# A change to a kernel

A Trainium2 kernel in raw Bass for eight cores. Each change is traced through the code before it is run; then its result is given, and at the end why.

## The inputs

From the reference program:

~~~python
kernel_name = 'mk_conv_seq_d4_conv_nhwc256_r4_e3513c'
~~~

The reference program's inputs, by name, type and shape, before any split over the cores:

~~~text
x: float32 [8, 56, 56, 64]
L0_conv_w_theta: float32 [64, 32]
L0_conv_b_theta: float32 [32]
L0_conv_w_phi: float32 [64, 32]
L0_conv_b_phi: float32 [32]
L0_conv_w_g: float32 [64, 32]
L0_conv_b_g: float32 [32]
L0_conv_w_out: float32 [32, 64]
L0_conv_b_out: float32 [64]
L1_conv_Wq: float32 [64, 64]
L1_conv_Wk: float32 [64, 64]
L1_conv_Wv1: float32 [64, 64]
L1_conv_Wv2: float32 [64, 64]
L1_conv_Wo: float32 [64, 64]
L1_conv_W1: float32 [64, 128]
L1_conv_b1: float32 [128]
L1_conv_W2: float32 [128, 64]
L1_conv_b2: float32 [64]
L1_conv_g_agg: float32 [64]
L1_conv_be_agg: float32 [64]
L1_conv_g_out: float32 [64]
L1_conv_be_out: float32 [64]
L2_conv_wqkv1: float32 [384, 64]
L2_conv_a1: float32 [1, 16]
L2_conv_g1: float32 [64]
L2_conv_b1: float32 [64]
L2_conv_wqkv2: float32 [384, 64]
L2_conv_a2: float32 [1, 16]
L2_conv_g2: float32 [64]
L2_conv_b2: float32 [64]
L2_conv_wqkv3: float32 [384, 64]
L2_conv_a3: float32 [1, 16]
L2_conv_g3: float32 [64]
L2_conv_b3: float32 [64]
L2_conv_wqkv4: float32 [384, 64]
L2_conv_a4: float32 [1, 16]
L2_conv_g4: float32 [64]
L2_conv_b4: float32 [64]
L2_conv_proj_w: float32 [64, 320]
L2_conv_proj_b: float32 [64]
L2_conv_gp: float32 [64]
L2_conv_bp: float32 [64]
L2_conv_edge_skel: int32 [2, 49]
L2_conv_edge_cay: int32 [2, 120]
L3_conv_w1: float32 [2, 8, 8, 8]
L3_conv_b1: float32 [2, 8, 8]
L3_conv_w2: float32 [2, 8, 8, 8]
L3_conv_b2: float32 [2, 8, 8]
~~~

## The kernel

This version passes the check below. Parts that the changes do not touch are left out, as marked.

~~~python
from contextlib import ExitStack
import numpy as np
import concourse.bass as bass
from concourse import mybir
F32 = mybir.dt.float32
BF16 = mybir.dt.bfloat16
ALU = mybir.AluOpType
ACT = mybir.ActivationFunctionType
AX = mybir.AxisListType
CORES = 8
B, H, W, C = 1, 56, 56, 64
N = H * W
P = 128
def on_chip(nc, ctx, signals, stage):
    def buffer(name, shape, dt=F32):
        return ctx.enter_context(nc.sbuf_tensor(f"{stage}_{name}", shape, dt))
    def semaphore(name):
        return signals.enter_context(nc.semaphore(f"{stage}_{name}"))
    return buffer, semaphore, ctx.enter_context(nc.psum_tensor(f"{stage}_banks", [P, 8, 512], F32))
def shifted(ap, offset, dims):
    return bass.AP(ap.tensor, ap.offset + offset, [list(ap.ap[0])] + [list(d) for d in dims])
def wait_for(engine, signal, value):
    if value > 0:
        engine.wait_ge(signal, value)
X_FIRST = 8
X_PARTS = (2, 4)
def load_rows(queue, dst, x, first, rest):
    ROW, NT = 64, H // 2
# ... lines 29 to 35 left out
def nonlocal_stage(nc, signals, x, w_theta, b_theta, w_phi, b_phi, w_g, b_g, w_out, b_out, identity, ident, tokens, later):
    D = w_theta.shape[1]
    A = D + 1
    TT = 2 * W
    NT = N // TT
    ROW = 64
    NQ = 8 * W
    QC = N // NQ
    PER = NQ // TT
    KT = [P] * (N // P) + [N % P]
    NK = len(KT)
    PAIRS = (NK + 1) // 2
    UNITS = QC * PAIRS
    G = 15
# ... lines 50 to 73 left out
    OWNER = {"T": "act", "P": "act", "G": "act", "A": "dve", "R": "act", "Y": "dve"}
# ... lines 75 to 82 left out
    with ExitStack() as ctx:
        sb, sem, ps = on_chip(nc, ctx, signals, "nl")
# ... lines 85 to 100 left out
        ident_in, w_in, wg_in, wo_in = sem("ident_in"), sem("w_in"), sem("wg_in"), sem("wo_in")
        cleared, ones_made, made, ident_b_made, warm_ready = sem("cleared"), sem("ones_made"), sem("made"), sem("ident_b_made"), sem("warm_ready")
        x_first, x_rest = sem("x_first"), sem("x_rest")
        side_mm, act_out, dve_out = sem("side_mm"), sem("act_out"), sem("dve_out")
        nmax_step, nmax_ready = sem("nmax_step"), sem("nmax_ready")
        score_mm, probs_ready, pv_done = sem("score_mm"), sem("probs_ready"), sem("pv_done")
        y_ready, rec_ready, out_ready = sem("y_ready"), sem("rec_ready"), sem("out_ready")
        out_of = {"act": act_out, "dve": dve_out}
        block = ctx.enter_context(nc.Block())
# ... lines 110 to 113 left out
        def _(sp):
            load_rows(sp, x_in, x, x_first, x_rest)
            load_later(sp)
        @block.tensor
        def _(pe):
            on_bank = {}
            def free(bank):
                if bank in on_bank:
                    e, count = emptied(on_bank[bank])
                    pe.wait_ge(out_of[e], count)
# ... lines 124 to 212 left out
            at = len(early)
# ... lines 214 to 227 left out
        def _(act):
            act.dma_start(ident[:, :], identity).then_inc(ident_in, 16)
            for t, w, v in ((w4[THETA], w_theta, b_theta), (w4[PHI], w_phi, b_phi)):
                act.dma_start(t[0:C, :, :], w.unsqueeze(1).broadcast_to([C, 4, D])).then_inc(w_in, 16)
                act.dma_start(t[C:C + 1, :, :], v.unsqueeze(0).unsqueeze(0).broadcast_to([1, 4, D])).then_inc(w_in, 16)
            act.wait_ge(cleared, 2)
            act.dma_start(wg[0:C, 0:D], w_g).then_inc(wg_in, 16)
            act.dma_start(wg[C:C + 1, 0:D], b_g.unsqueeze(0)).then_inc(wg_in, 16)
            for r in (0, 64):
                act.dma_start(wo[r:r + D, 0:C], w_out).then_inc(wo_in, 16)
                act.dma_start(wo[r + D:r + A, 0:C], b_out.unsqueeze(0)).then_inc(wo_in, 16)
            act.preload_act_table_set("natural_log_exp_and_others")
            def side_job(n):
# ... lines 241 to 252 left out
                if what == "G" and m == 0:
                    act.activation(g[:, 0:G, :], bank[:, 0:G * A].rearrange("p (m a) -> p m a", a=A), ACT.Copy).then_inc(act_out, 1)
                if what == "G" and m == 1:
                    act.activation(g[:, G:NK - 1, :], bank[:, 0:(NK - 1 - G) * A].rearrange("p (m a) -> p m a", a=A), ACT.Copy)
                    act.activation(g[0:KT[-1], NK - 1, :], bank[0:KT[-1], (NK - 1 - G) * A:(NK - G) * A], ACT.Copy).then_inc(act_out, 1)
            for n in range(len(early)):
                side_job(n)
            at = len(early)
            for n in range(UNITS + 1):
                if n < UNITS:
                    c, u = n // PAIRS, n % PAIRS
                    for m in pair(u):
# ... lines 265 to 268 left out
                        act.activation(probs[0:KT[m], i % 4, :], ps[0:KT[m], S_BANKS[i % 3], 0:NQ], ACT.Exp).then_inc(probs_ready, 1)
                if n:
                    for _ in beside[n - 1]:
                        side_job(at)
                        at += 1
            for _ in beside[UNITS]:
                side_job(at)
                at += 1
        @block.vector
        def _(dve):
# ... lines 279 to 285 left out
            dve.memset(wg[C:C + 1, D:A], 1.0).then_inc(made, 1)
            dve.memset(wo[D:A, C:C + 1], 1.0).then_inc(made, 1)
            dve.memset(wo[64 + D:64 + A, C:C + 1], 1.0).then_inc(made, 1)
            dve.wait_ge(ident_in, 16)
            dve.tensor_copy(ident_b[:, :], ident[:, :]).then_inc(ident_b_made, 1)
            def side_job(n):
                what, m = JOBS[n]
                if what == "A":
# ... lines 294 to 301 left out
            def maxima(c):
# ... lines 303 to 305 left out
                for n in range(PIECES):
                    dve.wait_ge(nmax_step, c * STEPS + 2 * n + 1)
                    ins = dve.tensor_copy(nmax_cols[:, :, :, n], rest.unsqueeze(2).broadcast_to([TT, PER, 2]))
                    if n == PIECES - 1:
                        ins.then_inc(nmax_ready, 1)
                        break
                    ins.then_inc(nmax_step, 1)
                    dve.wait_ge(nmax_step, c * STEPS + 2 * n + 2)
                    dve.tensor_tensor(left[:, n, :], rest, nmax_cols[:, :, 0, n], ALU.subtract).then_inc(nmax_step, 1)
                    rest = left[:, n, :]
            def sums_out(c):
                dve.wait_ge(pv_done, (c + 1) * PAIRS)
                for r in (0, 64):
                    ins = dve.tensor_copy(y[r:r + A, c % 2, :, 0:W], ps[r:r + A, 6 + c % 2, 0:NQ].rearrange("p (r w) -> p r w", w=W))
                ins.then_inc(y_ready, 1)
            def tokens_out(c, n):
# ... lines 322 to 326 left out
                dve.tensor_tensor(o[:, ts, :], pt[:, :, 0:C], rec[:, ts].unsqueeze(2).broadcast_to([P, PER, C]), ALU.mult).then_inc(dve_out, 1)
# ... lines 328 to 331 left out
            at = len(early)
            for n in range(UNITS + 1):
# ... lines 334 to 337 left out
                for _ in beside[n]:
                    side_job(at)
                    at += 1
        @block.gpsimd
        def _(pool):
            pool.memset(xT[C:C + 1, :], 1.0).then_inc(ones_made, 1)
            pool.wait_ge(ones_made, 1)
            clear_later(pool)
def triangle_stage(nc, signals, tokens, turned_or_nodes, k):
    HEADS, DK = 8, 8
    HH = HEADS // 2
    ROW = 64
    TT = 2 * ROW
    NT = H // 2
    CH = 8 * W
    NC = N // CH
    JP = 64
    PAD = JP * W
    GR = 4
    IIS = H // GR
    UI = 8
    NU = H // UI
    WB = 3
    SC = IIS * W
# ... lines 362 to 369 stand in the diff
    TL = 4
    NTL = W // TL
    TURNS = [[], [0], [1], [2, 3], [4, 5]] + [[tl] for tl in range(6, NTL)] + [[]]
    SUM_BANK, V2_BANK = 5, 7
    V_BANKS, S_BANKS = (0, 1, 6, 7), (2, 3, 4, 5)
    FIRST_T_BANKS = (0, 1, 4, 5)
    GROUPS = H // 4
    EPS = 1e-5
    T2 = NT // 2
    HALVES = [slice(0, T2), slice(T2, NT)]
    GT = T2 // 2
    FT = [(t, min(t + 4, h.stop)) for h in HALVES for t in range(h.start, h.stop, 4)]
    FT_HALF = len(FT) // 2
    K_BY = ["dve" if c % 2 == 0 else "act" for c in range(NC)]
    ident, smask, wk, wq, wv, wo, w1, w2, b1c, rows, ones = (k[n] for n in ("ident", "smask", "wk", "wq", "wv", "wo", "w1", "w2", "b1c", "rows", "ones"))
    with ExitStack() as ctx:
        sb, sem, ps = on_chip(nc, ctx, signals, "tri")
        x_t = tokens
        third = turned_or_nodes
        xT = third[:, :]
        S = sb("S", [P, HH, JP, W])
# ... lines 391 to 397 stand in the diff
        qT = v1s_[:, DK + V1S:DK + V1S + PAD]
        v1p, v2s = sb("v1p", [P, H, HH * DK]), sb("v2s", [P, HH, DK, W])
        stat = sb("stat", [P, 4, NT])
        km = area[:, 0:HH * N].rearrange("p (h n) -> p h n", h=HH)
        wv_ = area[:, 2 * TURNED:2 * TURNED + WB * WV].rearrange("p (b i d l) -> p b i d l", b=WB, i=UI, d=DH)
# ... lines 403 to 416 stand in the diff
        pads_cleared, v1s_cleared, woz_made = sem("pads_cleared"), sem("v1s_cleared"), sem("woz_made")
        prep_mm, prep_act, prep_dve, x_twice = sem("prep_mm"), sem("prep_act"), sem("prep_dve"), sem("x_twice")
        max_mm, max_out, max_step, less_ready = sem("max_mm"), sem("max_out"), sem("max_step"), sem("less_ready")
        s_mm, exp_done = sem("s_mm"), sem("exp_done")
        t_mm, t_act, t_dve, v1s_done = sem("t_mm"), sem("t_act"), sem("t_dve"), sem("v1s_done")
        dve_unit, pool_unit, used, v2_ready = sem("dve_unit"), sem("pool_unit"), sem("used"), sem("v2_ready")
        sum_mm, log_done, guessed, newton, rsum_done, half_done = (sem(n) for n in ("sum_mm", "log_done", "guessed", "newton", "rsum_done", "half_done"))
        wo_mm, wo_out, y_mm, ln = sem("wo_mm"), sem("wo_out"), sem("y_mm"), sem("ln")
# ... lines 425 to 430 stand in the diff
        for c in range(NC):
            PREP += [("K", c), ("Q", c)] + [("V", c // 2 - 1)] * (c % 2 == 0 and c > 0)
        FIRST_V = len(PREP)
        PREP += [("V", c) for c in range(3, NC)]
        BESIDE = {("max", 4): 3, ("max", 9): 4, ("exp", 4): 5, ("exp", 9): 6}
        PREP_BANK = [(V_BANKS + S_BANKS)[n % 8] if n < FIRST_V else V_BANKS[(n - FIRST_V) % 4] for n in range(len(PREP))]
        PREP_BY = {"T": lambda c: "act", "K": lambda c: K_BY[c], "Q": lambda c: "act" if K_BY[c] == "dve" else "dve", "V": lambda c: "act"}
        PREP_AT = {job: n for n, job in enumerate(PREP)}
# ... lines 439 to 442 left out
        ALL_V = sum(PREP_BY[w](c) == "act" for w, c in PREP)
        def turned_by(p, tl):
            return "dve" if p == 0 and tl % 2 else "act"
        t_by = {"act": t_act, "dve": t_dve}
        def taken_turns(p, tl, e):
            return sum(turned_by(q, t) == e for q in range(p + 1) for t in range(NTL if q < p else tl + 1))
        def t_bank(p, tl):
            return FIRST_T_BANKS[tl % 4] if p == 0 else tl % 2
# ... lines 451 to 459 stand in the diff
        def buffer_before(p, u):
            e, count = made_units(p, u)
            depth = WB if e == "dve" else POOL_WB
            return [q * UNITS + v + 1 for q in range(HH) for v in range(UNITS) if made_units(q, v) == (e, count - depth)]
        def s_bank(t, b):
# ... lines 465 to 470 stand in the diff
                e, count = prepared(n)
                pe.wait_ge(prep_by[e], count)
            on_bank = {}
            def prepare(n):
                what, c = PREP[n]
                if PREP_BANK[n] in on_bank:
                    emptied(on_bank[PREP_BANK[n]])
                on_bank[PREP_BANK[n]] = n
# ... lines 479 to 489 left out
                if what == "V":
                    pe.wait_ge(x_twice, NC)
                    for m in range(8):
                        n_ = 8 * c + m
                        for v in range(2):
                            x_j = shifted(xT[C * v:C * v + C, :], n_ * W, [[1, JP]]) if v == 0 else shifted(xT[C * v:C * v + C, :], n_, [[W, JP]])
                            mm = pe.matmul(pt[64 * v:64 * v + JP, m * C:(m + 1) * C], x_j, wv[C * v:C * v + C, 0:C], start=True, stop=True)
                mm.then_inc(prep_mm, 1)
            def score_tiles(t):
                for step in range(2):
                    for b in range(2):
                        for s in range(2):
                            j, r = 4 * t + 2 * b + step, 32 * (2 * b + s)
                            mm = pe.matmul(ps[64 * s:64 * s + JP, s_bank(t, b), step * HW:(step + 1) * HW].rearrange("p (h l) -> p h l", l=W),
                                           shifted(qT[r:r + 32, :], j, [[W, JP]]), km[r:r + 32, :, j * W:(j + 1) * W], start=True, stop=True)
# ... lines 505 to 510 left out
            for t in range(GROUPS):
# ... lines 512 to 516 left out
            for t in range(GROUPS):
                if t < 2:
                    pe.wait_ge(max_out, GROUPS - 1 + t)
# ... lines 520 to 523 left out
                    prepare(PREP_AT["V", BESIDE["exp", t]])
            def transposes(p, tls):
                if p == 0:
                    pe.wait_ge(exp_done, GROUPS)
                ring = len(FIRST_T_BANKS) if p == 0 else 2
                for tl in tls:
                    if tl >= ring:
                        e = turned_by(p, tl - ring)
                        pe.wait_ge(t_by[e], taken_turns(p, tl - ring, e))
# ... lines 533 to 552 stand in the diff
                for u in range(UNITS):
                    dh, ub = u // NU, u % NU
                    if ub == 0:
# ... lines 556 to 562 stand in the diff
                    products = buffer_of(p, u)
                    for r in range(2):
                        ii = 2 * ub + r
                        for d in range(DH):
                            for g in range(GR):
                                at = DK + dh * V1S + ((GR * ii + g) * DH + d) * PITCH - (DH * dh + d)
                                mm = pe.matmul(ps[32 * g:32 * g + 2 * DK, out_bank(p, ii // 7), (ii % 7) * W:(ii % 7 + 1) * W],
                                               v1s_[:, at:at + 2 * DK], products[:, GR * r + g, d, :], start=(dh == 0 and ii % 7 == 0 and d == 0), stop=(dh == 1 and ii % 7 == 6 and d == DH - 1))
                    mm.then_inc(used, 1)
            pe.wait_ge(half_done, 2 * HH)
            pe.wait_ge(woz_made, 1 + GR)
            for n in range(4):
                hf, gp = n // 2, n % 2
                if n >= 2:
                    pe.wait_ge(wo_out, n - 1)
                for p in range(HH):
                    for m in range(2):
                        mm = pe.matmul(ps[64 * m:64 * m + C, n % 2, 0:HC], woz[:, 2 * gp + m, p, :], A[p][:, hf * HC:(hf + 1) * HC], start=(p == 0), stop=(p == HH - 1))
# ... lines 581 to 614 left out
        def scaled_copy(engine, e, dst, src, scale):
            return engine.activation(dst, src, ACT.Copy, scale=scale) if e == "act" else engine.tensor_scalar(dst, src, scale, None, ALU.mult)
        def plain_copy(engine, e, dst, src):
            return engine.activation(dst, src, ACT.Copy) if e == "act" else engine.tensor_copy(dst, src)
        def keys_queries(engine, e, values_out=None):
            for n, (what, c) in enumerate(PREP[:FIRST_V]):
                pt, cols = ps[:, PREP_BANK[n], :], slice(c * CH, (c + 1) * CH)
                if what == "T" and e == "act":
                    engine.wait_ge(prep_mm, n + 1)
                    engine.activation(xT[0:C, cols].rearrange("p (r w) -> p r w", w=W), pt[0:C, :].rearrange("p (r w) -> p r w", w=ROW)[:, :, 0:W], ACT.Copy).then_inc(prep_act, 1)
                if what == "T" and e == "dve":
                    engine.wait_ge(prep_act, prepared(n)[1])
                    engine.tensor_copy(xT[C:2 * C, cols], xT[0:C, cols]).then_inc(x_twice, 1)
                if what == "V" and e == "act":
                    values_out(n)
                if what in "KQ" and PREP_BY[what](c) == e:
                    engine.wait_ge(prep_mm, n + 1)
                    if what == "K":
                        for m in range(HH):
                            ins = scaled_copy(engine, e, km[:, slot(m), cols], pt[:, 0:CH], smask[:, m:m + 1])
                    else:
                        ins = plain_copy(engine, e, qT[:, cols], pt[:, 0:CH])
                    ins.then_inc(prep_by[e], 1)
# ... lines 638 to 644 stand in the diff
            def values_out(n):
                c, pt = PREP[n][1], ps[:, PREP_BANK[n], :]
                act.wait_ge(prep_mm, n + 1)
                for s in range(2):
                    rows, cs = slice(64 * s, 64 * s + 64), slice(HH * DK * s, HH * DK * (s + 1))
                    act.activation(v1p[rows, 8 * c:8 * c + 8, :], pt[0:64, :].rearrange("p (i c) -> p i c", c=C)[:, :, cs], ACT.Copy)
                    ins = act.activation(v2s[rows, :, :, 8 * c:8 * c + 8].rearrange("p h d l -> p (h d) l"), pt[64:128, :].rearrange("p (l c) -> p c l", c=C)[:, cs, :], ACT.Copy)
                ins.then_inc(prep_act, 1)
            keys_queries(act, "act", values_out)
            for c in (3, 4):
                values_out(PREP_AT["V", c])
            for t in range(GROUPS):
                act.wait_ge(less_ready, t + 1)
                act.activation(S[:, :, 4 * t:4 * t + 4, :], S[:, :, 4 * t:4 * t + 4, :], ACT.Exp).then_inc(exp_done, 1)
                if ("exp", t) in BESIDE:
                    values_out(PREP_AT["V", BESIDE["exp", t]])
            def values_spread(p, dh):
                if p:
                    act.wait_ge(used, (p - 1) * UNITS + (dh + 1) * NU)
                else:
                    act.wait_ge(v1s_cleared, dh + 1)
                for s in range(2):
                    rows = slice(64 * s, 64 * s + 64)
                    ins = act.activation(shifted(v1s[dh][rows, :], s * DK, [[DH * PITCH, H], [PITCH, DH]]), v1p[rows, :, p * DK + DH * dh:p * DK + DH * dh + DH], ACT.Copy)
# ... lines 669 to 681 stand in the diff
                        turns_out(act, "act", p, tl)
            def zeros_round_wo():
                act.wait_ge(v1s_done, 2 * HH)
                act.activation(woz.rearrange("p g h c -> p (g h c)").rearrange("p (n q) -> p n q", q=P), ident[:, :].unsqueeze(1).broadcast_to([P, GR * HH * C // P, P]), ACT.Copy, scale=0.0).then_inc(woz_made, 1)
                act.wait_ge(woz_made, 1)
                for g in range(GR):
                    act.activation(woz[32 * g:32 * g + 32, g, :, :], wo[32 * g:32 * g + 32, :, :], ACT.Copy).then_inc(woz_made, 1)
            turns(0)
            values_near(0)
            values_spread(0, 0)
            for p in range(HH):
                if p:
                    values_spread(p, 0)
# ... lines 695 to 701 stand in the diff
                hf, gp = n // 2, n % 2
                act.wait_ge(wo_mm, n + 1)
                for m in range(2):
                    ins = act.activation(shifted(yT[0:C, :], (2 * gp + m + hf * (IIS // 2) * GR) * ROW, [[GR * ROW, IIS // 2], [1, W]]),
                                         ps[64 * m:64 * m + C, n % 2, 0:HC].rearrange("p (i l) -> p i l", l=W), ACT.Copy)
                ins.then_inc(wo_out, 1)
            def squares(h, n, half_):
                act.wait_ge(centred, 2 * n + half_ + 1)
                act.activation(t1[:, HALVES[half_], :], h[:, HALVES[half_], :], ACT.Square).then_inc(squared, 1)
            def reciprocal_roots(n, half_):
                ts = HALVES[half_]
                act.wait_ge(var_ready, 2 * n + half_ + 1)
                act.activation(stat[:, 3, ts], stat[:, 2, ts], ACT.Ln).then_inc(log_ready, 1)
                act.wait_ge(log_ready, 2 * n + half_ + 1)
                act.activation(stat[:, 3, ts], stat[:, 3, ts], ACT.Exp, scale=-0.5).then_inc(rstd_ready, 1)
# ... lines 717 to 729 left out
                    act.activation(hT[0:C, a * TT:b * TT], ps[0:C, c % 2, 0:(b - a) * TT], ACT.Copy).then_inc(hT_out, 1)
                    if c > cs[0]:
                        hidden_out(c - 1)
                hidden_out(cs[-1])
            for h_ in range(2):
                squares(h2, 1, h_)
                reciprocal_roots(1, h_)
        def weighted(engine, p, u, values):
# ... lines 738 to 744 stand in the diff
        def _(pool):
            pool.memset(qT[:, N:PAD], 0.0).then_inc(pads_cleared, 1)
            pool.memset(S[:, :, H:JP, :], 0.0).then_inc(pads_cleared, 1)
            pool.memset(v1s_[:, 0:DK + V1S], 0.0).then_inc(v1s_cleared, 1)
            pool.wait_ge(s_mm, GROUPS)
# ... lines 750 to 758 stand in the diff
            def maxima():
                for t in range(GROUPS):
                    dve.wait_ge(max_mm, t + 1)
                    if t == 0:
                        dve.tensor_copy(mx[:, :, :, :], group(t)).then_inc(max_out, 1)
                        continue
                    dve.wait_ge(max_out, t)
                    dve.tensor_tensor(mx[:, :, :, :], group(t), mx[:, :, :, :], ALU.max).then_inc(max_out, 1)
                dve.wait_ge(max_out, GROUPS)
                dve.tensor_tensor(mx[:, 0, :, :], mx[:, 0, :, :], mx[:, 1, :, :], ALU.max).then_inc(max_step, 1)
                dve.wait_ge(max_step, 1)
                dve.tensor_tensor(mx[:, 0, 0, :], mx[:, 0, 0, :], mx[:, 0, 1, :], ALU.max).then_inc(max_step, 1)
            def less_maxima():
                dve.wait_ge(max_step, 2)
                for t in range(GROUPS):
                    dve.wait_ge(s_mm, t + 1)
                    to = S[:, :, 4 * t:4 * t + 4, :].rearrange("p h (b j) l -> p b j h l", b=2)
                    most = mx[:, 0, 0, :].rearrange("p (h l) -> p h l", h=HH).unsqueeze(1).unsqueeze(1).broadcast_to([P, 2, 2, HH, W])
# ... lines 777 to 789 stand in the diff
            for tl in range(NTL):
                if turned_by(0, tl) == "dve":
                    turns_out(dve, "dve", 0, tl)
            dve.wait_ge(prep_act, ALL_V)
# ... lines 794 to 804 stand in the diff
                    if u == NEWTON_AT:
                        reciprocals(p)
            for f in range(2):
                heads_out(HH - 1, f)
            steps = 0
            def step(ins):
                nonlocal steps
                ins.then_inc(ln, 1)
                steps += 1
            def spread(src, dst, half_):
# ... lines 815 to 818 left out
                step(dve.tensor_scalar(stat[:, 1, ts], stat[:, 0, ts], -1.0 / C, None, ALU.mult))
                dve.wait_ge(ln, steps)
                dve.tensor_tensor(dst[:, ts, :], src[:, ts, :], stat[:, 1, ts].unsqueeze(2).broadcast_to([P, T2, C]), ALU.add).then_inc(centred, 1)
            def variance(half_, n):
# ... lines 823 to 826 left out
                dve.tensor_scalar(stat[:, 2, ts], stat[:, 0, ts], 1.0 / C, EPS, ALU.mult, ALU.add).then_inc(var_ready, 1)
            def scaled(src, dst, gain, half_, n):
# ... lines 829 to 831 left out
                step(dve.scalar_tensor_tensor(t, v, -0.5, rstd, ALU.mult, ALU.mult))
                dve.wait_ge(ln, steps)
                step(dve.tensor_tensor(t, t, rstd, ALU.mult))
                dve.wait_ge(ln, steps)
                step(dve.scalar_tensor_tensor(rstd, t, 1.5, rstd, ALU.add, ALU.mult))
                dve.wait_ge(ln, steps)
                step(dve.tensor_tensor(src[:, ts, :], src[:, ts, :], stat[:, 3, ts].unsqueeze(2).broadcast_to([P, T2, C]), ALU.mult))
                dve.wait_ge(ln, steps)
                step(dve.tensor_tensor(src[:, ts, :], src[:, ts, :], rows[:, gain, :].unsqueeze(1).broadcast_to([P, T2, C]), ALU.mult))
                dve.wait_ge(ln, steps)
                return dve.tensor_tensor(dst, src[:, ts, :], rows[:, gain + 1, :].unsqueeze(1).broadcast_to([P, T2, C]), ALU.add)
# ... lines 843 to 854 left out
            for half_, ts in enumerate(HALVES):
                dve.wait_ge(h_ready, half_ + 1)
                step(dve.tensor_tensor(t0[:, ts, :], h1[:, ts, :], rows[:, 0, :].unsqueeze(1).broadcast_to([P, T2, C]), ALU.add))
# ... lines 858 to 867 left out
def triangle_constants(nc, ctx, signals, a, nodes):
    DK, HH, GR = 8, 4, 4
    SCALE = 1.0 / float(DK) ** 0.5
    buffer = lambda name, shape: ctx.enter_context(nc.sbuf_tensor(f"tri_{name}", shape, F32))
    sem = lambda name: signals.enter_context(nc.semaphore(f"tri_{name}"))
    k = {"mask": buffer("mask", [P, 2 * HH]), "smask": buffer("smask", [P, HH]),
         "wo": buffer("wo", [P, HH, C]), "w2": buffer("w2", [2 * C, C]), "b1c": buffer("b1c", [P, 1]),
         "rows": buffer("rows", [P, 5, C]), "ones": buffer("ones", [P, 32])}
# ... lines 876 to 878 left out
    loaded, cleared, made = sem("loaded"), sem("cleared"), sem("made")
    w = lambda name: a["L1_conv_" + name]
    CLEARED = 5
    LOADS = 5 + 6 + 2 * GR + 3 + 2 * 2
    def load(queue):
# ... lines 884 to 886 left out
        plain += [(k["w1"][0:C, :], w("W1")), (k["w2"][:, :], w("W2")), (k["b1c"][:, :], w("b1").unsqueeze(1))]
# ... lines 888 to 890 left out
        for g in range(GR):
            for s in range(2):
                r = 32 * g + DK * s
                plain.append((k["wo"][r:r + DK, :, :], w("Wo")[s * HH * DK:(s + 1) * HH * DK, :].rearrange("(p d) c -> d p c", d=DK)))
        for n_, name in enumerate(("b2", "g_agg", "be_agg", "g_out", "be_out")):
            for r in ((0, P),) if n_ < 3 else ((0, W), (64, W)):
                plain.append((k["rows"][r[0]:r[0] + r[1], n_, :], w(name).unsqueeze(0).broadcast_to([r[1], C])))
# ... lines 898 to 905 left out
    def make(dve):
        dve.memset(k["ones"][:, :], 0.0).then_inc(made, 1)
# ... lines 908 to 912 left out
        dve.tensor_tensor(k["smask"][:, :], k["mask"][:, 0:HH], k["mask"][:, HH:2 * HH], ALU.add).then_inc(made, 1)
# ... lines 914 to 916 left out
def graph_stage(nc, signals, nodes, tokens, ident, k_):
    L = 4
    HEADS, DH = 8, 8
# ... lines 920 to 922 left out
    ES = k_["edges"]
    E = [ES[l % 2] for l in range(L)]
# ... lines 925 to 929 left out
    GT = 7
    NG = T2 // GT
    PAIRS = T2 // 2
# ... lines 933 to 955 left out
    with ExitStack() as ctx:
        sb, sem, ps = on_chip(nc, ctx, signals, "gat")
# ... lines 958 to 974 left out
        cleared = sem("cleared")
        spare_rows_zero = sem("spare_rows_zero")
        x_new = sem("x_new")
        xg_mm, xg_out, z_mm, az_done, expz_done, lnz_done, z_done, s_mm = (sem(n) for n in ("xg_mm", "xg_out", "z_mm", "az_done", "expz_done", "lnz_done", "z_done", "s_mm"))
        smax_done, s_sub, s_exp = sem("smax_done"), sem("s_sub"), sem("s_exp")
        turn_mm, proj_mm, xT_out, v2_out, acc_done = (sem(n) for n in ("turn_mm", "proj_mm", "xT_out", "v2_out", "acc_done"))
        st_mm, st_out, sig_mm, sig_done, v2g_mm, msg_done, agg_mm, agg_done = (
            sem(n) for n in ("st_mm", "st_out", "sig_mm", "sig_done", "v2g_mm", "msg_done", "agg_mm", "agg_done"))
        ln, root, sq_done, cent, var_ready, rstd_ready, normed, gained = (
            sem(n) for n in ("ln", "root", "sq_done", "cent", "var_ready", "rstd_ready", "normed", "gained"))
        block = ctx.enter_context(nc.Block())
# ... lines 986 to 989 left out
        def _(pe):
# ... lines 991 to 1077 left out
            def back(l, k):
# ... lines 1079 to 1091 left out
                def values(n):
                    gr, u = n // 2, n % 2
                    wait(msg_done, lk * 2 * NG + max(n - 1, 0)) if n >= 2 else wait(msg_done, lk * 2 * NG)
                    pe.matmul(ps[0:E[l], 2 + n % 2, 0:GT * C], gat[g][1][:, u * E[l]:(u + 1) * E[l]], v2[:, k, GT * gr:GT * gr + GT, :], start=True, stop=True).then_inc(v2g_mm, 1)
                def sums(n):
# ... lines 1097 to 1123 left out
        def _(act):
# ... lines 1125 to 1130 left out
            def scores_by_edge(l, k):
# ... lines 1132 to 1134 left out
                for j, (s_, t0, nt, nq) in enumerate(TURNS[l]):
                    act.wait_ge(st_mm, turned + j + 1)
                    act.activation(shifted(sT[0:E[l], k, 0, 0, :], (4 * s_ * TJ[g] + t0) * 16, [[8, 2 * nt], [TJ[g] * 16, nq], [1, HEADS]]),
                                   ps[0:E[l], 7, 0:2 * nt * P].rearrange("p (m g h) -> p m g h", g=4, h=32)[:, :, 0:nq, 0:HEADS], ACT.Copy).then_inc(st_out, 1)
            def front(l, k):
                base = before(NJ, l, k)
                sbase = before(NS, l, k)
                def score_exp(s_):
                    act.wait_ge(s_sub, sbase + s_ + 1)
                    act.activation(se[:, k, s_, 0:CW[l]], se[:, k, s_, 0:CW[l]], ACT.Exp).then_inc(s_exp, 1)
                done = 0
                for n in range(NJ[l] + 1):
                    if n:
                        t = az[:, (n - 1) % ZB, 0:cw(l, n - 1)]
                        act.wait_ge(az_done, base + n)
                        act.activation(t, t, ACT.Exp, scale=-1.0).then_inc(expz_done, 1)
# ... lines 1151 to 1155 left out
                    if n:
                        act.wait_ge(expz_done, base + n)
                        act.activation(t, t, ACT.Ln, bias=one[:, 0:1]).then_inc(lnz_done, 1)
# ... lines 1159 to 1171 left out
            def reciprocal_root(n, k):
                nonlocal roots
                act.wait_ge(var_ready, n + 1)
                act.activation(stat[:, k, 3, :], stat[:, k, 2, :], ACT.Ln).then_inc(root, 1)
                roots += 1
                act.wait_ge(root, roots)
                act.activation(stat[:, k, 3, :], stat[:, k, 3, :], ACT.Exp, scale=-0.5).then_inc(rstd_ready, 1)
# ... lines 1179 to 1195 left out
        def _(pool):
            def row(n):
                return rows[:, n, :].unsqueeze(1).broadcast_to([P, T2, C])
            def layer_norm_end(n, k, gain):
                beside = k and n < LK - 1
                pool.wait_ge(cent, n + 1)
                if beside:
                    pool.tensor_tensor(sq[:, :, :], yn[:, k, :, :], yn[:, k, :, :], ALU.mult).then_inc(sq_done, 1)
                pool.tensor_tensor(X[:, k, :, :], yn[:, k, :, :], row(gain), ALU.mult).then_inc(gained, 1)
                if beside:
                    pool.wait_ge(var_ready, n + 1)
                    pool.tensor_tensor(stat[:, k, 3, :], stat[:, k, 2, :], half[:, :], ALU.pow).then_inc(rstd_ready, 1)
                pool.wait_ge(normed, n + 1)
                pool.tensor_tensor(X[:, k, :, :], X[:, k, :, :], row(gain + 1), ALU.add).then_inc(x_new, 1)
            for l in range(L):
                for k in range(STREAMS):
                    layer_norm_end(l * STREAMS + k, k, 2 * l)
        @block.vector
        def _(dve):
# ... lines 1215 to 1221 left out
            def front(l, k):
# ... lines 1223 to 1233 left out
                def less_maxima(s_):
# ... lines 1235 to 1239 left out
                    dve.tensor_tensor(se[:, k, s_, 0:CW[l]].rearrange("p (m e) -> p m e", e=E[l]), pt,
                                      smax[:, k, s_, 0:m].unsqueeze(2).broadcast_to([P, m, E[l]]), ALU.subtract).then_inc(s_sub, 1)
# ... lines 1242 to 1266 left out
            def norm_centre(k, n):
# ... lines 1268 to 1272 left out
                dve.tensor_scalar(stat[:, k, 1, :], stat[:, k, 0, :], -1.0 / C, None, ALU.mult).then_inc(ln, 1)
# ... lines 1274 to 1276 left out
            def norm_spread(k, n):
# ... lines 1278 to 1282 left out
                dve.tensor_scalar(stat[:, k, 2, :], stat[:, k, 0, :], 1.0 / C, EPS, ALU.mult, ALU.add).then_inc(var_ready, 1)
            def step(ins):
                nonlocal steps
                ins.then_inc(ln, 1)
                steps += 1
                dve.wait_ge(ln, steps)
            def newton(k):
# ... lines 1290 to 1293 left out
            def norm_scaled(k, n):
# ... lines 1295 to 1298 left out
                dve.tensor_tensor(X[:, k, :, :], X[:, k, :, :], each(k, 3), ALU.mult).then_inc(normed, 1)
# ... lines 1300 to 1305 left out
            def back(l, k):
                lk = l * STREAMS + k
                nonlocal steps
                def messages(n):
# ... lines 1310 to 1318 left out
                    dve.tensor_tensor(msg[0:E[l], n % 2, :, :].rearrange("p t (h d) -> p t h d", d=DH),
                                      ps[0:E[l], 2 + n % 2, 0:GT * C].rearrange("p (t h d) -> p t h d", h=HEADS, d=DH), s_, ALU.mult).then_inc(msg_done, 1)
                def sums_out(gr):
                    dve.wait_ge(agg_mm, lk * 2 * NG + 2 * gr + 2)
                    r = rs[:, GT * HEADS * gr:GT * HEADS * (gr + 1)].unsqueeze(2).broadcast_to([P, GT * HEADS, DH])
                    ins = dve.tensor_tensor(y[:, GT * gr:GT * gr + GT, :].rearrange("p t (h d) -> p (t h) d", d=DH),
                                            ps[:, 4 + gr % 2, 0:GT * C].rearrange("p (n d) -> p n d", d=DH), r, ALU.mult)
                    ins.then_inc(agg_done, 1)
# ... lines 1327 to 1353 left out
            for k in range(STREAMS):
# ... lines 1355 to 1361 left out
                dve.tensor_tensor(y[:, :, :], acc[:, k, :, :], rows[:, 2 * L, :].unsqueeze(1).broadcast_to([P, T2, C]), ALU.add).then_inc(ln, 1)
# ... lines 1363 to 1369 left out
def graph_constants(nc, ctx, signals, a):
    L, BETA, J = 4, 0.8, W + 7
    T2 = H // 4
    edges = (a["L2_conv_edge_skel"], a["L2_conv_edge_cay"])
    ES = [e.shape[1] for e in edges]
    buffer = lambda name, shape, dt=F32: ctx.enter_context(nc.sbuf_tensor(f"gat_{name}", shape, dt))
    sem = lambda name: signals.enter_context(nc.semaphore(f"gat_{name}"))
# ... lines 1377 to 1379 left out
    loaded, cleared, chained = sem("loaded"), sem("loads_cleared"), sem("chained")
    CLEARED, LOADS = 10, 2 * L + 3 + 4 + 5 + 2 + 4
    def later(ctx):
# ... lines 1383 to 1408 left out
        def make(dve):
# ... lines 1410 to 1412 left out
            def step(ins):
                nonlocal steps
                ins.then_inc(chained, 1)
# ... lines 1416 to 1434 left out
KW, KH = W // 2 + 1, H // 2 + 1
DFT_PARTS = [("w_real", KW), ("w_imag", KW), ("h_real", KH), ("h_imag", KH), ("back_h_real", H), ("back_h_imag", H), ("back_w", 64)]
def fourier_constants(nc, ctx, signals, a):
    D = 2 * C
    buffer = lambda name, shape: ctx.enter_context(nc.sbuf_tensor(f"fft_{name}", shape, F32))
    sem = lambda name: signals.enter_context(nc.semaphore(f"fft_{name}"))
    k = {"tab": buffer("tab", [P, sum(n for _, n in DFT_PARTS)]), "w": [buffer("w1", [P, D]), buffer("w2", [P, D])], "b": [buffer("b1", [P, 1]), buffer("b2", [P, 1])]}
    loaded, cleared = sem("loaded"), sem("rows_cleared")
    LOADS = 5
    def later(tokens):
# ... lines 1445 to 1448 left out
        def clear(pool):
            pool.memset(tokens[:, H // 2:, :], 0.0).then_inc(cleared, 1)
# ... lines 1451 to 1457 left out
def fourier_stage(nc, signals, x, ident, k, out):
    LAMBDA = 0.01
    T, ROW = 32, 64
# ... lines 1461 to 1464 left out
    BANKS = 8
    GT = 7
# ... lines 1467 to 1479 left out
    with ExitStack() as ctx:
        sb, sem, ps = on_chip(nc, ctx, signals, "fft")
        Z = sb("Z", [P, C, KW])
        S = sb("S", [P, KW, KH])
# ... lines 1484 to 1488 left out
        Y = sb("Y", [P, H // 2, C])
        cleared, mm_done, stored = sem("cleared"), sem("mm_done"), sem("stored")
        out_by = {e: sem(f"{e}_out") for e in ("act", "dve")}
        clipped, shrunk = sem("clipped"), sem("shrunk")
        block = ctx.enter_context(nc.Block())
        tabs = lambda name, rows=slice(0, P): tab[rows, TAB[name]]
        @block.sync
        def _(sp):
            image = out[0].rearrange("(t u) w c -> u w t c", u=2)
            for j in range(LAST):
                sp.wait_ge(out_by["dve"], copied("dve", FIRST["back_w"] + j + 1))
                for u in range(2):
                    ts = slice(GT * j, GT * j + GT)
                    sp.dma_start(image[u, :, ts, :], Y[ROW * u:ROW * u + W, ts, :]).then_inc(stored, 16)
            sp.wait_ge(stored, 16 * 2 * LAST)
        @block.tensor
        def _(pe):
# ... lines 1506 to 1515 left out
            for j in range(4):
                at = bank("along_w", j)
# ... lines 1518 to 1524 left out
            for j in range(2):
                at = bank("along_h", j)
# ... lines 1527 to 1536 left out
            for j in range(4):
                at = bank("turn", j)
# ... lines 1539 to 1544 left out
            for j in range(8):
                at = bank("back_h", j)
# ... lines 1547 to 1551 left out
            for j in range(LAST):
                at = bank("back_w", j)
# ... lines 1554 to 1557 left out
        def copies(engine, e, copy):
            for name, j in [(name, j) for name, count in STAGE for j in range(count)]:
# ... lines 1560 to 1562 left out
                engine.wait_ge(mm_done, job + 1)
                at = ps[:, job % BANKS, :]
# ... lines 1565 to 1570 left out
                if name == "turn":
                    m = min(8, KW - 8 * j)
                    if j == 0:
                        engine.wait_ge(cleared, 2)
# ... lines 1575 to 1577 left out
                if name == "dense1":
                    engine.activation(S1[:, cols], at[:, 0:HALF[j]], ACT.Relu, bias=bd[0][:, 0:1]).then_inc(out_by[e], 1)
                if name == "dense2":
                    v = S2[:, :, :].rearrange("p a b -> p (a b)")[:, cols]
                    c = clip[:, j, 0:HALF[j]]
                    engine.tensor_scalar(v, at[:, 0:HALF[j]], bd[1][:, 0:1], None, ALU.add).then_inc(out_by[e], 1)
                    engine.wait_ge(out_by[e], copied(e, job + 1))
                    engine.tensor_scalar(c, v, LAMBDA, -LAMBDA, ALU.min, ALU.max).then_inc(clipped, 1)
                    engine.wait_ge(clipped, j + 1)
                    engine.tensor_tensor(v, v, c, ALU.subtract).then_inc(shrunk, 1)
# ... lines 1588 to 1592 left out
        def _(act):
            copies(act, "act", lambda to, src: act.activation(to, src, ACT.Copy).then_inc(out_by["act"], 1))
        @block.vector
        def _(dve):
            copies(dve, "dve", lambda to, src: dve.tensor_copy(to, src).then_inc(out_by["dve"], 1))
        @block.gpsimd
        def _(pool):
            pool.memset(turned[:, :, :], 0.0).then_inc(cleared, 1)
            pool.wait_ge(cleared, 1)
            pool.memset(V[:, :, :], 0.0).then_inc(cleared, 1)
def dft_tables():
# ... lines 1604 to 1619 left out
    at = 0
# ... lines 1621 to 1690 left out
~~~

## The check

Each version is built for the chip and then run in the instruction-level simulator with its race detector on. The run must end, and the outputs must be finite and agree with the reference within bounds. A version can fail by a data race, a semaphore race, a deadlock, NaN or inf, wrong values, a read of memory that it has not written, or a refusal by the build. The simulator fills memory that was never written with NaN and refuses most reads of bytes that still belong to an earlier tile.

## Change 1, to the kernel above

~~~diff
--- before.py
+++ after.py
@@ -362,8 +362,9 @@
     HC = SC // 2
     HW = HH * W
     UNITS = 2 * NU
-    POOL_UNITS, POOL_WB = (2, 5, 9, 12), 2
-    OWNER = ["pool" if u in POOL_UNITS else "dve" for u in range(UNITS)]
+    POOL_UNITS, POOL_WB = [(2, 5, 9, 12)] + [(2, 4, 7, 9, 12)] * (HH - 1), 2
+    OWNER = ["pool" if u in POOL_UNITS[p] else "dve" for p in range(HH) for u in range(UNITS)]
+    BY_DMA = (2, 3)
     NEWTON_AT = 7
     DH = DK // 2
     PITCH = 2 * DK
@@ -391,7 +392,10 @@
         mx = sb("mx", [P, 2, 2, HW])
         TURNED, WV = N, UI * DH * W
         area = sb("area", [P, max(2 * TURNED + WB * WV, HH * N)])
-        E = area[:, 0:2 * TURNED].rearrange("p (b i l) -> p b i l", b=2, l=W)
+        behind = S[:, :, :, :].rearrange("p a j l -> p (a j l)")
+        slot = lambda p: HH - 1 - p
+        in_slot = lambda p: behind[:, slot(p) * JP * W:(slot(p) + 1) * JP * W]
+        E = [at.rearrange("p (i l) -> p i l", l=W) for at in (area[:, 0:TURNED], area[:, TURNED:2 * TURNED], in_slot(0)[:, 0:N], area[:, 0:TURNED])]
         V1S = H * DH * PITCH
         v1s_ = sb("v1s", [P, DK + 2 * V1S])
         v1s = [v1s_[:, DK + b * V1S:DK + (b + 1) * V1S] for b in range(2)]
@@ -403,14 +407,12 @@
         pool_wv = third.rearrange("p (b i d l) -> p b i d l", b=POOL_WB, i=UI, d=DH)
         v2_near = ps[:, V2_BANK, 0:DK * W].rearrange("p (d l) -> p d l", l=W)
         sums = ps[:, SUM_BANK:SUM_BANK + 2, 0:HC]
-        slot = lambda p: HH - 1 - p
-        A = [S[:, slot(p), 0:IIS, :].rearrange("p j l -> p (j l)") for p in range(HH)]
-        rsum = [S[:, slot(p), IIS:2 * IIS, :].rearrange("p j l -> p (j l)").rearrange("p (f n) -> p f n", f=2) for p in range(HH)]
-        guess = [S[:, slot(p), 2 * IIS:3 * IIS, :].rearrange("p j l -> p (j l)").rearrange("p (f n) -> p f n", f=2) for p in range(HH)]
+        A = [in_slot(1)[:, p * SC:(p + 1) * SC] for p in range(HH)]
+        rsum = mx[:, :, :, :].rearrange("p a b x -> p (a b x)")[:, 0:SC].rearrange("p (f n) -> p f n", f=2)
+        guess = area[:, 2 * TURNED + WB * WV:2 * TURNED + WB * WV + SC].rearrange("p (f n) -> p f n", f=2)
         woz = v1p[:, :, :].rearrange("p i c -> p (i c)")[:, 0:GR * HH * C].rearrange("p (g h c) -> p g h c", g=GR, h=HH)
         yT = area[:, 0:H * ROW]
         hT = third
-        behind = S[:, :, :, :].rearrange("p a j l -> p (a j l)")
         hid = behind[:, 0:NT * TT]
         t0, t1, h1, h2 = (behind[:, NT * TT + n * NT * C:NT * TT + (n + 1) * NT * C].rearrange("p (t c) -> p t c", c=C) for n in range(4))
         X = third.rearrange("p (k n t c) -> p k n t c", k=2, n=2, c=C)[:, :, 0]
@@ -425,6 +427,8 @@
         centred, squared, var_ready, log_ready, rstd_ready = (sem(n) for n in ("centred", "squared", "var_ready", "log_ready", "rstd_ready"))
         h_ready, hT_mm, hT_out, hid_mm, hid_out, f_mm, out_ready = (sem(n) for n in (
             "h_ready", "hT_mm", "hT_out", "hid_mm", "hid_out", "f_mm", "out_ready"))
+        e_out, e_in = ({p: sem(f"e_{way}{p}") for p in BY_DMA} for way in ("out", "in"))
+        scratch = {p: nc.dram_tensor(f"tri_turned{p}", (2, JP, JP, W), F32, kind="Internal").ap() for p in BY_DMA}
         block = ctx.enter_context(nc.Block())
         PADS = 2
         PREP = [("T", c) for c in range(NC)]
@@ -451,9 +455,15 @@
         def out_bank(p, f):
             return 2 + (2 * p + f) % 3
         unit_by = {"dve": dve_unit, "pool": pool_unit}
+        def wait_turned(engine, p):
+            if p in BY_DMA:
+                engine.wait_ge(e_in[p], 2 * 16)
+                return
+            for e in ("act", "dve"):
+                engine.wait_ge(t_by[e], taken_turns(p, NTL - 1, e))
         def made_units(p, u):
-            e = OWNER[u]
-            return e, p * OWNER.count(e) + OWNER[:u + 1].count(e)
+            n = p * UNITS + u
+            return OWNER[n], OWNER[:n + 1].count(OWNER[n])
         def buffer_of(p, u):
             e, count = made_units(p, u)
             return wv_[:, (count - 1) % WB, :, :, :] if e == "dve" else pool_wv[:, (count - 1) % POOL_WB, :, :, :]
@@ -465,6 +475,20 @@
             return S_BANKS[2 * (t % 2) + b]
         def group(t):
             return ps[:, S_BANKS[2 * (t % 2)]:S_BANKS[2 * (t % 2)] + 2, 0:2 * HW].rearrange("p b (j x) -> p b j x", j=2)
+        @block.sync
+        def _(sp):
+            sp.wait_ge(exp_done, GROUPS)
+            for p in BY_DMA:
+                for s in range(2):
+                    sp.dma_start(scratch[p][s].rearrange("i j l -> i (j l)"), in_slot(p)[64 * s:64 * s + 64, :]).then_inc(e_out[p], 16)
+            for p in BY_DMA:
+                sp.wait_ge(e_out[p], 2 * 16)
+                if p == BY_DMA[0]:
+                    wait_turned(sp, 0)
+                else:
+                    sp.wait_ge(used, (p - 2) * UNITS)
+                for s in range(2):
+                    sp.dma_start(E[p][64 * s:64 * s + 64, :, :], scratch[p][s, 0:H].rearrange("i j l -> j i l")).then_inc(e_in[p], 16)
         @block.tensor
         def _(pe):
             def emptied(n):
@@ -533,20 +557,17 @@
                     for m in range(TL):
                         mm = pe.transpose(ps[0:JP, t_bank(p, tl), m * P:(m + 1) * P], shifted(S[:, slot(p), 0, :], TL * tl + m, [[W, JP]]), ident[:, :])
                     mm.then_inc(t_mm, 1)
-            def all_turned(p):
-                for e in ("act", "dve"):
-                    pe.wait_ge(t_by[e], taken_turns(p, NTL - 1, e))
             def sums_over_j(p):
                 if p:
                     pe.wait_ge(rsum_done, p)
                 for hf in range(2):
                     for g in range(GR):
-                        mm = pe.matmul(ps[32 * g:32 * g + 32, SUM_BANK + hf, 0:HC], ones[:, :], shifted(E[:, p % 2, 0, :], (hf * (IIS // 2) * GR + g) * W, [[GR * W, IIS // 2], [1, W]]), start=True, stop=True)
+                        mm = pe.matmul(ps[32 * g:32 * g + 32, SUM_BANK + hf, 0:HC], ones[:, :], shifted(E[p][:, 0, :], (hf * (IIS // 2) * GR + g) * W, [[GR * W, IIS // 2], [1, W]]), start=True, stop=True)
                 mm.then_inc(sum_mm, 1)
             emptied(len(PREP) - 1)
             transposes(0, range(NTL))
             for p in range(HH):
-                all_turned(p)
+                wait_turned(pe, p)
                 sums_over_j(p)
                 if p >= 2:
                     pe.wait_ge(half_done, 2 * (p - 2) + 2)
@@ -556,7 +577,7 @@
                         pe.wait_ge(v1s_done, 2 * p + dh + 1)
                     if p and dh == 0 and 2 * ub + 1 == 7:
                         pe.wait_ge(half_done, 2 * (p - 1) + 1)
-                    if p + 1 < HH:
+                    if p + 1 < HH and p + 1 not in BY_DMA:
                         transposes(p + 1, TURNS[u])
                     e, count = made_units(p, u)
                     pe.wait_ge(unit_by[e], count)
@@ -638,7 +659,7 @@
         def turns_out(engine, e, p, tl):
             engine.wait_ge(t_mm, p * NTL + tl + 1)
             for s in range(2):
-                ins = plain_copy(engine, e, E[64 * s:64 * s + 64, p % 2, :, TL * tl:TL * tl + TL], ps[0:JP, t_bank(p, tl), :].rearrange("p (l s n) -> p s n l", l=TL, s=2)[:, s, 0:H, :])
+                ins = plain_copy(engine, e, E[p][64 * s:64 * s + 64, :, TL * tl:TL * tl + TL], ps[0:JP, t_bank(p, tl), :].rearrange("p (l s n) -> p s n l", l=TL, s=2)[:, s, 0:H, :])
             ins.then_inc(t_by[e], 1)
         @block.scalar
         def _(act):
@@ -669,13 +690,13 @@
                 ins.then_inc(v1s_done, 1)
             def values_near(p):
                 if p:
-                    act.wait_ge(dve_unit, p * OWNER.count("dve"))
+                    act.wait_ge(dve_unit, OWNER[:p * UNITS].count("dve"))
                 act.activation(v2_near, v2s[:, p, :, :], ACT.Copy).then_inc(v2_ready, 1)
             def first_guess(p):
                 act.wait_ge(sum_mm, p + 1)
-                act.activation(guess[p], sums, ACT.Ln).then_inc(log_done, 1)
+                act.activation(guess, sums, ACT.Ln).then_inc(log_done, 1)
                 act.wait_ge(log_done, p + 1)
-                act.activation(guess[p], guess[p], ACT.Exp, scale=-1.0).then_inc(guessed, 1)
+                act.activation(guess, guess, ACT.Exp, scale=-1.0).then_inc(guessed, 1)
             def turns(p):
                 for tl in range(NTL):
                     if turned_by(p, tl) == "act":
@@ -695,7 +716,7 @@
                     values_near(p)
                 first_guess(p)
                 values_spread(p, 1)
-                if p + 1 < HH:
+                if p + 1 < HH and p + 1 not in BY_DMA:
                     turns(p + 1)
             zeros_round_wo()
             for n in range(4):
@@ -738,7 +759,7 @@
             dh, ub = u // NU, u % NU
             for at in buffer_before(p, u):
                 engine.wait_ge(used, at)
-            e = E[:, p % 2, UI * ub:UI * ub + UI, :].unsqueeze(2).broadcast_to([P, UI, DH, W])
+            e = E[p][:, UI * ub:UI * ub + UI, :].unsqueeze(2).broadcast_to([P, UI, DH, W])
             v = values[:, DH * dh:DH * dh + DH, :].unsqueeze(1).broadcast_to([P, UI, DH, W])
             return engine.tensor_tensor(buffer_of(p, u), e, v, ALU.mult)
         @block.gpsimd
@@ -750,9 +771,8 @@
             pool.memset(v1s_[:, DK + V1S:], 0.0).then_inc(v1s_cleared, 1)
             pool.wait_ge(prep_act, ALL_V)
             for p in range(HH):
-                for e in ("act", "dve"):
-                    pool.wait_ge(t_by[e], taken_turns(p, NTL - 1, e))
-                for u in POOL_UNITS:
+                wait_turned(pool, p)
+                for u in POOL_UNITS[p]:
                     weighted(pool, p, u, v2s[:, p, :, :]).then_inc(pool_unit, 1)
         @block.vector
         def _(dve):
@@ -777,13 +797,13 @@
                     dve.tensor_tensor(to, group(t).rearrange("p b j (h l) -> p b j h l", h=HH), most, ALU.subtract).then_inc(less_ready, 1)
             def reciprocals(p):
                 dve.wait_ge(guessed, p + 1)
-                dve.tensor_tensor(sums, sums, guess[p], ALU.mult).then_inc(newton, 1)
+                dve.tensor_tensor(sums, sums, guess, ALU.mult).then_inc(newton, 1)
                 dve.wait_ge(newton, p + 1)
-                dve.scalar_tensor_tensor(rsum[p], sums, 2.0, guess[p], ALU.subtract, ALU.mult).then_inc(rsum_done, 1)
+                dve.scalar_tensor_tensor(rsum, sums, 2.0, guess, ALU.subtract, ALU.mult).then_inc(rsum_done, 1)
             def heads_out(p, f):
                 dve.wait_ge(rsum_done, p + 1)
                 dve.wait_ge(used, p * UNITS + (UNITS if f else NU + 4))
-                dve.scalar_tensor_tensor(A[p][:, f * HC:(f + 1) * HC], ps[:, out_bank(p, f), 0:HC], -1.0, rsum[p][:, f, :], ALU.mult, ALU.mult).then_inc(half_done, 1)
+                dve.scalar_tensor_tensor(A[p][:, f * HC:(f + 1) * HC], ps[:, out_bank(p, f), 0:HC], -1.0, rsum[:, f, :], ALU.mult, ALU.mult).then_inc(half_done, 1)
             keys_queries(dve, "dve")
             maxima()
             less_maxima()
@@ -794,11 +814,10 @@
             for p in range(HH):
                 if p:
                     heads_out(p - 1, 0)
-                for e in ("act", "dve"):
-                    dve.wait_ge(t_by[e], taken_turns(p, NTL - 1, e))
+                wait_turned(dve, p)
                 dve.wait_ge(v2_ready, p + 1)
                 for u in range(UNITS):
-                    if OWNER[u] == "dve":
+                    if OWNER[p * UNITS + u] == "dve":
                         weighted(dve, p, u, v2_near).then_inc(dve_unit, 1)
                     if u == 0 and p:
                         heads_out(p - 1, 1)
~~~

### Trace

1. The hunks, in order.
   - Constants: `POOL_UNITS` per head, `OWNER` over 56 entries, `BY_DMA = (2, 3)`.
   - Buffers: `E` becomes a list; `E[2]` lies in S slot 3 and `E[3]` shares `E[0]`'s bytes.
   - `A` is packed into `in_slot(1)`. There is one `rsum` in `mx` and one `guess` at the end of `area`.
   - Semaphores `e_out` and `e_in`, and DRAM `scratch` for heads 2 and 3.
   - `wait_turned`, and `made_units` over a global index.
   - A new sync program carries the DMAs.
   - PE: `all_turned` is replaced, and the transposes for heads 2 and 3 are dropped.
   - Scalar: `turns_out`, the `values_near` count, `guess`, and turns skipped.
   - GpSimd and vector: `E[p]`, the new waits, the new owners, the shared `rsum`.

2. Sizes. N = 3136, a slot is 64·56 = 3584, SC = 784, HC = 392, WV = 8·4·56 = 1792. `area` is max(6272 + 5376, 12544) = 12544 elements, and `guess` occupies 11648..12431, inside it. `mx` has 2·2·224 = 896 elements and `rsum` takes 784. `A` takes 4·784 = 3136 of slot(1) = 2. No SBUF allocation grows.

3. Can the single `guess` or `rsum` be overwritten early? Scalar writes `guess` for p after `sum_mm` ≥ p+1, and PE's `sums_over_j(p)` waits `rsum_done` ≥ p, which follows vector's last read of the older guess. `rsum` for p is written at u = 7, behind both `heads_out(p-1, ...)` reads on the same vector queue, and `heads_out(p, ...)` waits `rsum_done` ≥ p+1. The last `mx` reads are also vector's own, in `less_maxima`. The waits named order `guess`; for `rsum`, `reciprocals(p)` also waits `newton` ≥ p+1, raised by a vector instruction after those reads, before it writes.

4. Counts. Head 0: vector makes 0,1,3,4,6,7,8,10,11,13 (ten) and GpSimd four. Later heads: vector nine, GpSimd five at 2,4,7,9,12. `made_units(1, 0)` gives vector 11. `buffer_before` looks up count − depth in the same global numbering, so for (1,0) it finds count 8, unit 10, and `used` ≥ 11. For GpSimd (1,2) the count is 5, minus 2 is 3, unit 9, `used` ≥ 10. `values_near(1)` waits `dve_unit` ≥ 10, and vector then waits `v2_ready` ≥ 2. All of these values are reachable.

5. The DMA route for head 2. After `exp_done` ≥ 14 slot 1 goes out by two DMAs of 64 partitions; `e_out[2]` ≥ 32 is the full count of both. The load then waits for all head-0 turns, so the transposes reading slot 3 are done before `E[2]` overwrites it. The layout: S holds partition i, free (j, l); the load reads `i j l -> j i l` with i in 0..55 into 64 partitions × 56 × 56. That equals what `turns_out` stored. The last dim is a contiguous run of 56 elements, and 64·56 = 3584 runs over 16 engines is 224 each. Readers wait `e_in[2]` ≥ 32, the full count again, so the Trainium skill's DMA page warning about a partial count with two DMAs on one semaphore is met.

6. Do the outgoing DMAs read written bytes in j = 56..63? GpSimd's `memset(S[:, :, H:JP, :], 0.0)` writes them and raises `pads_cleared`. The line that waits for `PADS` is left out, so nothing is concluded there.

7. Head 3. `E[3]` overwrites `E[0]` after `used` ≥ 14. That value means PE has consumed all fourteen head-0 products, hence both product engines have finished reading `E[0]`, and `sums_over_j(0)` came earlier on PE. Slot 0 was copied out before. This is ordered.

8. Is anything stuck? PE for p = 2 waits only `e_in[2]`, which depends on exps and head-0 turns. `e_in[3]` needs `used` ≥ 14, reached before PE arrives at p = 3. `turns(2)` and `turns(3)` vanish from scalar and PE together. No cycle appears.

9. Now the moved `A`. `heads_out(0, 0)` writes `A[0][:, 0:392]`, which is S slot 2, flat 0..391, that is j = 0..6 with every l. Slot 2 is head 1's scores, still the source of PE's `transposes(1, ...)`. Previously `A[0]` sat in slot 3, head 0's own, whose transposes had ended. When do head 1's transposes end? `TURNS` by u: 0 none, 1 [0], 2 [1], 3 [2,3], 4 [4,5], 5 [6], 6 [7], ... 10 [11], 11 [12], 12 [13], 13 none. So tl = 12 is issued after unit 10's matmuls and tl = 13 after unit 11's. Each reads `shifted(S[:, slot(p), 0, :], TL * tl + m, [[W, JP]])`: for tl = 12 and 13, columns l = 48..55 in every j, including j = 0..6. The bytes overlap, for example flat 48..55.

10. What orders vector's write behind those reads? `heads_out(0, 0)` waits `rsum_done` ≥ 1, its own increment, and `used` ≥ 0·14 + NU + 4 = 11. `used` = 11 is raised by the last matmul of unit 10, before tl = 12 on the PE queue. The preceding vector work is `weighted(0, 13)`, count 10, whose buffer needs count 7, unit 8, `used` ≥ 9. That is weaker.

11. Could `wait_turned(dve, 1)` close it? It would, but it stands after `heads_out(p - 1, 0)` in the loop. `reciprocals(0)` waits `guessed` ≥ 1, which scalar reaches before `turns(1)`. The earlier vector waits on `t_act` concern head 0 only. In practice unit 13's product takes time, so PE may be past tl = 13 already, but PE can also be held at tl = 12 by `t_by` for tl = 10 on scalar while `used` is already 11. Nothing orders the write after the reads.

12. The second half, `heads_out(0, 1)`, waits `used` ≥ 14. Matmuls finish in program order, so tl = 13 is done by then. `A[1]`..`A[3]` come later still and are safe.

13. The tail. `h1` and `h2` now cover slot 2, all of `A`. `h1` already overlapped the old `A[1]`, in both halves. The lines that write it are left out. No new conclusion is drawn.

14. Weighing: layouts, counts and DMA waits hold. The one fault found is the unordered write of `A[0]`'s first half into slot 2 against PE's reads for tl = 12 and 13. On likely timing the values survive, so the race detector should report it before any wrong value. The forecast is a data race.

Verdict before the run: it fails with a data race (chance of passing: 14 in 100).

### Result

The version failed with a data race.

~~~text
RaceCondition: Single-core race (core 0)
WRITE(tri_S) without proper synchronization with prior op READ(tri_S) which is PE instruction #1697, but this WRITE is only synchronized with PE instructions through #1696.
Prior Instruction I-3950 :  PE Matmult wait:S[tri_t_act]>=18 out=[dt.float32@tri_banks_set:[[4096, 64], [1, 128]]] in=[dt.float32@ident_set:[[128, 128], [1, 128]], dt.float32@tri_S_set+7216:[[14336, 128], [56, 64]]] start_tensor_calc=True stop_tensor_calc=True is_transpose=True tile_size=(128, 64) tile_position=(0, 0) 
Current Instruction I-6141 : DVE TensorScalarPtr wait:S[tri_used]>=11 out=[dt.float32@tri_S_set+7168:[[14336, 128], [1, 392]]] in=[dt.float32@tri_banks_set+1024:[[4096, 128], [1, 392]], -1, dt.float32@tri_mx_set:[[896, 128], [1, 392]]] op0=AluOpType.mult reverse0=False op1=AluOpType.mult reverse1=False apply_transpose=False is_tensor_scalar_addr=False is_scalar_tensor_tensor=True is_tensor_tensor_scan=False negate_second_output=False  update:S[tri_half_done]++1
~~~

## Trying a fix

Steps 9 to 11 found this fault. PE #1697 waits `tri_t_act` ≥ 18 and reads `tri_S`+7216, tl = 12 of head 1; I-6141 writes 392 elements from 7168 behind `tri_used` ≥ 11. The repair must supply PE's completion of tl = 13: `t_mm` ≥ `2 * NTL`, placed in `heads_out`.

~~~diff
--- before.py
+++ after.py
@@ -803,4 +803,5 @@
             def heads_out(p, f):
                 dve.wait_ge(rsum_done, p + 1)
+                dve.wait_ge(t_mm, 2 * NTL)
                 dve.wait_ge(used, p * UNITS + (UNITS if f else NU + 4))
                 dve.scalar_tensor_tensor(A[p][:, f * HC:(f + 1) * HC], ps[:, out_bank(p, f), 0:HC], -1.0, rsum[:, f, :], ALU.mult, ALU.mult).then_inc(half_done, 1)
~~~

`t_mm` reaches 28 only when head 1's tl = 13 is done, and every earlier read of slot 2 precedes it on PE. No deadlock is seen: vector has issued all its head-0 products, tl = 13 comes before PE's wait for unit 12, and scalar's `turns(1)` needs only `t_mm`. Heads 2 and 3 add nothing to the count. The remaining risk is a hidden fault in left-out lines: the pad wait before the outgoing DMAs, or `h1` over `A`. Chance of passing: 85 in 100.

The patched version passed the check.

The patched version passed, which confirms the missing order; it was not run on a chip. The patch cures the fault: `t_mm` ≥ 28 comes after head 1's last transposes. It gives up the overlap of the first write to `A[0]` with tl = 12 and 13. `heads_out(0, 0)` could instead wait `used` ≥ 13, that is `NU + 6`, since tl = 13 precedes unit 12's matmuls; that form was not run, and it would wait for those matmuls too. The two risks named rest on left-out lines.

## Why change 1 failed

A wait orders the write after the instruction that raises the semaphore, and after what is itself ordered before that instruction. By the Trainium skill's page on TensorE, matmuls complete in program order, so this covers the earlier matmuls on PE but none that come after. Tl = 12 and 13 follow the one that was counted.

In the kernel before the change, `A[0]` lay in slot 3, whose transposes were finished.

A chip could be harmed too (not run). Engines are ordered only by semaphores, and PE may stand at tl = 12 while the write lands, which would corrupt head 1's scores.

The trace in hindsight. Steps 9 and 10 decided it, and step 11 named the hold on tl = 10 that the message shows.

Step 8 is false in "PE for p = 2 waits only `e_in[2]`". PE also waits `rsum_done` ≥ 2, `half_done` ≥ 2 and later ≥ 3, and `v1s_done`, besides the product waits. The passing run shows that no deadlock follows.

Steps 6 and 13 rest on left-out lines. Step 14's "On likely timing the values survive" is a guess. The pass of the patched version bears out the DMA route, the shared `guess` and `rsum`, and the counts, in the simulator only and not each alone.

To carry over. When a result buffer is moved into memory that another head's transposes still read, find the last of those reads in the PE order. Check that the writer's wait counts that read itself or something ordered after it, not merely a matmul issued before it.
